# A change to a kernel

A Trainium2 kernel in raw Bass. Each change is traced through the code before it is run; then its result is given, and at the end why.

## The inputs

The reference program's inputs, by name, type and shape:

~~~text
x: float32 [128, 64, 256]
cond_256: float32 [128, 64]
L0_cond_weight: float32 [256]
L0_cond_bias: float32 [256]
L0_cond_lin_w: float32 [256, 64]
L0_cond_lin_b: float32 [256]
L1_cond_attn_gamma_w: float32 [256, 64]
L1_cond_attn_beta_w: float32 [256, 64]
L1_cond_W_q: float32 [256, 256]
L1_cond_W_k: float32 [256, 256]
L1_cond_W_v: float32 [256, 256]
L1_cond_W_o: float32 [256, 256]
L1_cond_attn_alpha_w: float32 [256, 64]
L1_cond_ffn_gamma_w: float32 [256, 64]
L1_cond_ffn_beta_w: float32 [256, 64]
L1_cond_gate_w: float32 [1024, 256]
L1_cond_hidden_w: float32 [1024, 256]
L1_cond_out_w: float32 [256, 1024]
L1_cond_out_b: float32 [256]
L1_cond_ffn_alpha_w: float32 [256, 64]
~~~

## The kernel

This version passes the check below. Parts that the changes do not touch are left out, as marked.

~~~python
from contextlib import ExitStack
import concourse.bass as bass
from concourse import mybir
ALU = mybir.AluOpType
ACT = mybir.ActivationFunctionType
F32 = mybir.dt.float32
F32R = mybir.dt.float32r
AX_X = mybir.AxisListType.X
P = 128
BATCH, SEQ, D = 128, 64, 256
HEADS, DH, HID, COND = 16, 16, 1024, 64
TOKENS = BATCH * SEQ
KT = D // P
HT = HID // P
BLK = 512
TILES = BLK // P
NBLK = TOKENS // BLK
PART = BLK // 2
PSEQ = PART // SEQ
NPART = 2 * NBLK
HALF = P // 2
NC = 4
VW = 2 * DH
SCALE = (HEADS / D) ** 0.5
LN_EPS, RMS_EPS = 1e-5, 1e-6
SHIFT, A_GAMMA, A_BETA, A_ALPHA, F_GAMMA, F_BETA, F_ALPHA = range(7)
# ... lines 27 to 38 stand in the diff
            return ctx.enter_context(nc.sbuf_tensor(name, shape, dt))
        def sem(name):
            return ctx.enter_context(nc.semaphore(name))
# ... lines 42 to 48 stand in the diff
        vecs = sb("vecs", [P, 4, KT])
        w_sq = sb("w_sq", [P, KT])
        ident = sb("ident", [P, P])
        mean_col = sb("mean_col", [P, 1])
        minus_half = sb("minus_half", [P, TILES])
        mask = sb("mask", [P, 4])
        pair = sb("pair", [P, 4])
        w_hi = sb("w_hi", [P, 4, KT, D], F32R)
        w_lo = sb("w_lo", [P, 4, KT, D], F32R)
# ... lines 58 to 60 left out
        xin = [sb(f"xin{i}", [P, TILES, D]) for i in range(2)]
        stats = sb("stats", [P, TILES, 6])
        merge = sb("merge", [P, 5, TILES])
# ... lines 64 to 70 stand in the diff
        q_heads = sb("q_heads", [P, 2, KT, PSEQ, 2 * SEQ])
        k_heads = sb("k_heads", [P, 2, KT, PSEQ, 2 * SEQ])
        v_diag = sb("v_diag", [P, 2, PSEQ, 2 * NC, VW])
        least = [sb(f"least{i}", [P, 8]) for i in range(2)]
        row_sum = [sb(f"row_sum{i}", [P, 8]) for i in range(2)]
        inv_sum = [sb(f"inv_sum{i}", [P, 8]) for i in range(2)]
        probs = [sb(f"probs{i}", [P, 8 * SEQ]) for i in range(2)]
        probsT = [sb(f"probsT{i}", [P, NC * P]) for i in range(2)]
        att_hi = sb("att_hi", [P, 2, PART], F32R)
# ... lines 80 to 86 stand in the diff
        tanh = sb("tanh", [P, BLK])
        late = sb("late", [P, 4 * BLK])
# ... lines 89 to 91 left out
        prod, act_gate = late[:, 2 * BLK:3 * BLK], late[:, 3 * BLK:4 * BLK]
        ffn_raw = [x_res[:, 3:5].rearrange("p b k c -> p (b k c)"), late[:]]
# ... lines 94 to 100 stand in the diff
        w_hi_made, w_lo_made, pairs_made = sem("w_hi_made"), sem("w_lo_made"), sem("pairs_made")
        ffn_hi_made, ffn_lo_made = sem("ffn_hi_made"), sem("ffn_lo_made")
# ... lines 103 to 120 stand in the diff
        out_mm, gated_f_made, y_made = sem("out_mm"), sem("gated_f_made"), sem("y_made")
        block = ctx.enter_context(nc.Block())
        def is_part(m):
            return 0 <= m < NPART
        def is_seq(g):
# ... lines 126 to 131 stand in the diff
            return mod[:, row, kt, m * PSEQ:(m + 1) * PSEQ].unsqueeze(2).broadcast_to([P, PSEQ, SEQ])
        def block_mod(row, kt, b):
            return mod[:, row, kt, 2 * b * PSEQ:2 * (b + 1) * PSEQ].unsqueeze(2).broadcast_to([P, 2 * PSEQ, SEQ])
        def by_seq(ap):
            return ap.rearrange("p (s t) -> p s t", t=SEQ)
        def kt_by_seq(ap):
            return ap.rearrange("p k (s t) -> p k s t", t=SEQ)
        def res_part(m):
            return x_res[:, m // 2 % RES, :, m % 2 * PART:(m % 2 + 1) * PART]
        def work_parts():
            return work.rearrange("p (k c) -> p k c", k=KT)
# ... lines 143 to 147 left out
        def _(sp):
# ... lines 149 to 151 left out
            def store(b):
                for mt in range(KT):
                    sp.wait_ge(y_made, 2 * b + mt + 1)
# ... lines 155 to 179 stand in the diff
                sp.wait_ge(stored[i], 16 * KT * len(range(i, NBLK, RES)))
        @block.tensor
        def _(pe):
# ... lines 183 to 186 left out
            def modulation():
                for i in range(7 * KT):
                    row, kt = i // KT, i % KT
                    mm = pe.matmul(bank[i // 4][:, (i % 4) * P:(i % 4 + 1) * P],
# ... lines 191 to 205 stand in the diff
                        mm = three_pass(work[:, mt * PART:(mt + 1) * PART], w_hi[:, w, kt, mt * P:(mt + 1) * P],
                                        w_lo[:, w, kt, mt * P:(mt + 1) * P], xn_hi[:, kt], xn_lo[:, kt],
                                        kt == 0, kt == KT - 1)
                return mm
            def keys(m):
# ... lines 211 to 225 stand in the diff
                        mm = three_pass(work[:, t * D:(t + 1) * D], xn_hi[:, kt, tok], xn_lo[:, kt, tok],
                                        w_hi[:, WV, kt], w_lo[:, WV, kt], kt == 0, kt == KT - 1)
# ... lines 228 to 286 stand in the diff
                        mm = pe.matmul(score_bank[half][:, mt * P:(mt + 1) * P], q_heads[rows, m % 2, mt, j],
# ... lines 288 to 297 stand in the diff
                mm.then_inc(probs_turned, 1)
            def times_values(g):
                m, j = g // PSEQ, g % PSEQ
                if j == 0:
                    pe.wait_ge(v_out, m + 1)
# ... lines 303 to 312 left out
            def up(out, which, f):
                b, t = f // HT, f % HT
                for kt in range(KT):
                    cols = slice(kt * HID + t * P, kt * HID + (t + 1) * P)
                    mm = three_pass(out, ffn_hi[:, which, cols], ffn_lo[:, which, cols], xf_hi[b % 2][:, kt],
                                    xf_lo[b % 2][:, kt], kt == 0, kt == KT - 1)
                return mm
            def gate(f):
                if f == 0:
                    pe.wait_ge(ffn_lo_made, WCHUNK)
                if f % HT == 0:
# ... lines 324 to 333 stand in the diff
                pe.wait_ge(prod_lo_made, f + 1)
                if t == 0 and b >= 1:
                    pe.wait_ge(gated_f_made, 2 * b)
                for mt in range(KT):
                    cols = slice(t * D + mt * P, t * D + (mt + 1) * P)
# ... lines 339 to 373 stand in the diff
                if t == 0:
# ... lines 375 to 381 left out
            def merge_stats(b):
# ... lines 383 to 386 left out
                dve.tensor_tensor(merge[:, 2], stats[:, :, 2], stats[:, :, 5], ALU.add).then_inc(merged, 1)
                dve.wait_ge(merged, 2 * b + 1)
                dve.tensor_scalar(mean[b % 2][:], merge[:, 0], 0.5, None, ALU.mult)
                dve.scalar_tensor_tensor(out=merge[:, 3], in0=merge[:, 1], scalar=0.25, in1=merge[:, 1],
                                         op0=ALU.mult, op1=ALU.mult)
# ... lines 392 to 397 stand in the diff
                    dve.wait_ge(shift_made, 3)
                if b == 3:
                    dve.wait_ge(ffn_lo_made, WCHUNK)
                if m % 2 == 0 and b >= RES:
# ... lines 402 to 416 stand in the diff
                                  ALU.add).then_inc(sum_made, 1)
                dve.wait_ge(sum_made, g + 1)
                if g >= 2:
                    dve.wait_ge(probs_made, g - 1)
                dve.reciprocal(inv_sum[g % 2][:], row_sum[g % 2][:]).then_inc(inv_sum_made, 1)
            def attended_lo(m):
                dve.wait_ge(att_hi_made, m + 1)
                dve.tensor_tensor(kt_by_seq(att_lo[:]), out_bank.rearrange("p (s h t) -> p h s t", h=2, t=SEQ),
                                  kt_by_seq(att_hi[:].bitcast(F32)), ALU.subtract).then_inc(att_lo_made, 1)
            def gate_attention(m):
                dve.wait_ge(wo_mm, m + 1)
                if m >= 1:
# ... lines 429 to 456 stand in the diff
                cols = slice(i * PART, (i + 1) * PART)
                dve.tensor_tensor(xf_lo[b % 2][:, :, cols], normed_f[:], xf_hi[b % 2][:, :, cols].bitcast(F32),
                                  ALU.subtract).then_inc(lo_f, 1)
            def activate(f):
                dve.wait_ge(tanh_made, f + 1)
                if f >= 1:
                    dve.wait_ge(prod_made, f)
                dve.scalar_tensor_tensor(out=act_gate, in0=tanh[:], scalar=1.0, in1=gate_bank,
                                         op0=ALU.add, op1=ALU.mult).then_inc(act_made, 1)
# ... lines 466 to 471 left out
            def product_lo(f):
                dve.wait_ge(prod_hi_made, f + 1)
                if f >= 2:
                    dve.wait_ge(out_mm, f - 1)
                dve.tensor_tensor(prod_lo[f % 2][:], prod, prod_hi[f % 2][:].bitcast(F32), ALU.subtract
                                  ).then_inc(prod_lo_made, 1)
            def gate_ffn(b):
# ... lines 479 to 481 left out
                for mt in range(KT):
                    dve.scalar_tensor_tensor(out=by_seq(gated_f[:, mt]), in0=by_seq(y_bank[mt]),
                                             scalar=vecs[:, OUT_B, mt:mt + 1], in1=block_mod(F_ALPHA, mt, b),
                                             op0=ALU.add, op1=ALU.mult).then_inc(gated_f_made, 1)
            def split_ffn_weights(c):
                dve.wait_ge(ffn_hi_made, c + 1)
# ... lines 488 to 493 stand in the diff
            def by_half(g):
# ... lines 495 to 506 stand in the diff
                op = dve.tensor_scalar(mod[:, SHIFT, kt], mod[:, SHIFT, kt], vecs[:, LN_B, kt:kt + 1],
                                       vecs[:, LN_W, kt:kt + 1], ALU.add, ALU.mult)
            op.then_inc(shift_made, 1)
            dve.wait_ge(shift_made, 2)
# ... lines 511 to 548 stand in the diff
        def _(act):
# ... lines 550 to 561 stand in the diff
                if m >= 1:
                    act.wait_ge(v_mm, m)
                act.activation(xn_hi[:], normed_a[:], ACT.Copy).then_inc(hi_a, 1)
            def split_hi_f(m):
                b, i = m // 2, m % 2
                act.wait_ge(xn_f, m + 1)
                if b >= 2:
                    act.wait_ge(hidden_mm, HT * (b - 1))
                act.activation(xf_hi[b % 2][:, :, i * PART:(i + 1) * PART], normed_f[:], ACT.Copy).then_inc(hi_f, 1)
            def heads_out(heads, m, side):
                for a in range(2):
                    op = act.activation(heads[:, m % 2, :, :, a * SEQ:(a + 1) * SEQ], kt_by_seq(work_parts()),
                                        ACT.Copy, scale=pair[:, side + a:side + a + 1])
# ... lines 575 to 585 stand in the diff
                if m >= 2:
                    act.wait_ge(attended, PSEQ * (m - 1))
                for s in range(2):
                    for ho in range(2):
                        src = work[s * HALF:(s + 1) * HALF].rearrange("p (t c w) -> p t c w", t=2, w=VW)
                        dst = v_diag[ho * HALF:(ho + 1) * HALF, m % 2].rearrange("p (t s) c w -> p t s c w", s=2)
                        op = act.activation(dst[:, :, s, :, ho * DH:(ho + 1) * DH],
# ... lines 593 to 605 stand in the diff
                    act.wait_ge(attended, g - 1)
                act.activation(probsT[g % 2][:], turn_bank, ACT.Copy).then_inc(probsT_out, 1)
            def attended_hi(m):
                act.wait_ge(attended, PSEQ * (m + 1))
# ... lines 610 to 623 left out
            def split_ffn_weights(c):
                if c % 8 == 0:
                    act.wait_ge(ffn_loaded, 32 + 2 * c)
                act.activation(ffn_cols(ffn_hi, c), raw_cols(c), ACT.Copy,
                               scale=1.0 if c < 8 else 0.5).then_inc(ffn_hi_made, 1)
            def grouped(g):
                return w_hi[:, WQ:WK + 1].rearrange("p w k d -> p (w k d)").rearrange(
# ... lines 631 to 637 stand in the diff
                               bias=vecs[:, LIN_B, kt:kt + 1])
            act.activation(mod[:, 1].rearrange("p k s -> p (k s)"), bank[0][:, 2 * P:4 * P], ACT.Copy)
            for i in range(1, 4):
                width = min(4 * P, 7 * KT * P - 4 * P * i)
# ... lines 642 to 680 stand in the diff
        def _(pool):
# ... lines 682 to 693 stand in the diff
                    pool.wait_ge(lo_a, m)
                pool.tensor_tensor(kt_by_seq(normed_a[:]), kt_by_seq(res_part(m)), part_mod(A_GAMMA, m), ALU.mult
                                   ).then_inc(gamma_a, 1)
            def apply_beta_a(m):
                pool.wait_ge(scaled_a, m + 1)
                pool.tensor_tensor(kt_by_seq(normed_a[:]), kt_by_seq(normed_a[:]), part_mod(A_BETA, m), ALU.add
                                   ).then_inc(xn_a, 1)
            def split_lo_a(m):
                pool.wait_ge(hi_a, m + 1)
                pool.tensor_tensor(xn_lo[:], normed_a[:], xn_hi[:].bitcast(F32), ALU.subtract).then_inc(lo_a, 1)
            def apply_gamma_f(m):
                pool.wait_ge(resid_made, m + 1)
                if m >= 1:
                    pool.wait_ge(lo_f, m)
                pool.tensor_tensor(kt_by_seq(normed_f[:]), kt_by_seq(res_part(m)), part_mod(F_GAMMA, m), ALU.mult
                                   ).then_inc(gamma_f, 1)
# ... lines 710 to 713 left out
            def normalise_tokens(b, t):
                if t == 0:
                    pool.wait_ge(rstd_made, b + 1)
                op = pool.tensor_scalar(xin[b % 2][:, t], xin[b % 2][:, t], mean[b % 2][:, t:t + 1],
                                        rstd[b % 2][:, t:t + 1], ALU.subtract, ALU.mult)
                if t % 2 == 1:
                    op.then_inc(x_normed, 1)
            def normalise_probs(g):
                pool.wait_ge(inv_sum_made, g + 1)
                by_head = probs[g % 2][:].rearrange("p (h k) -> p h k", k=SEQ)
                pool.tensor_tensor(by_head, by_head, inv_sum[g % 2][:].unsqueeze(2).broadcast_to([P, 8, SEQ]), ALU.mult
                                   ).then_inc(probs_made, 1)
# ... lines 726 to 734 left out
            pool.memset(minus_half[:], -0.5).then_inc(consts_set, 1)
# ... lines 736 to 768 stand in the diff
    import numpy as np
# ... lines 770 to 805 left out
~~~

## The check

Each version is built for the chip and then run in the instruction-level simulator with its race detector on. The run must end, and the outputs must be finite and agree with the reference within bounds. A version can fail by a data race, a semaphore race, a deadlock, NaN or inf, wrong values, a read of memory that it has not written, or a refusal by the build. The simulator fills memory that was never written with NaN and refuses most reads of bytes that still belong to an earlier tile.

## Change 1, to the kernel above

~~~diff
--- before.py
+++ after.py
@@ -27,12 +27,12 @@
 WQ, WK, WV, WO = range(4)
 LN_W, LN_B, LIN_B, OUT_B = range(4)
 RES = 5
-FFN_AT = 14
-FIRST_SLOT = -16
+FFN_AT = 15
+FIRST_SLOT = -8
 LAST_SLOT = FFN_AT + HT * NBLK + 2
 FFN_TILES = HT * NBLK
 WCHUNK = 12
-SPLIT_AT = -8
+SPLIT_AT = -3
 def conditioned_block(nc, x, cond_t, mod_w, feat_vecs, attn_w, gate_w, hidden_w, out_w, identity, head_mask, out_t):
     with ExitStack() as ctx:
         def sb(name, shape, dt=F32):
@@ -42,7 +42,7 @@
         psum = ctx.enter_context(nc.psum_tensor("psum", [P, 8, BLK], F32))
         bank = [psum[:, i] for i in range(8)]
         gate_bank, hidden_bank, y_bank = bank[0], bank[1], bank[2:4]
-        score_bank, turn_bank, norm_bank = bank[4:6], bank[4], bank[5]
+        score_bank, turn_bank, norm_bank = bank[4:6], bank[0], bank[1]
         out_bank, work = bank[6], bank[7]
         scores = psum[:, 4:6, 0:KT * 2 * SEQ].rearrange("p g (h k) -> p g h k", k=SEQ)
         mod = sb("mod", [P, 7, KT, BATCH])
@@ -64,7 +64,8 @@
         mean = [sb(f"mean{i}", [P, TILES]) for i in range(2)]
         rstd = [sb(f"rstd{i}", [P, TILES]) for i in range(2)]
         squares_a = sb("squares_a", [P, KT, PART])
-        mean_sq_a = sb("mean_sq_a", [P, 2])
+        square_sum_a = sb("square_sum_a", [P, PART])
+        mean_sq = sb("mean_sq", [P, 4])
         normed_a = sb("normed_a", [P, KT, PART])
         xn_hi = sb("xn_hi", [P, KT, PART], F32R)
         xn_lo = sb("xn_lo", [P, KT, PART], F32R)
@@ -80,7 +81,7 @@
         att_lo = sb("att_lo", [P, 2, PART], F32R)
         gated_a = sb("gated_a", [P, KT, PART])
         squares_f = sb("squares_f", [P, KT, PART])
-        mean_sq_f = sb("mean_sq_f", [P, 2])
+        square_sum_f = sb("square_sum_f", [P, PART])
         normed_f = sb("normed_f", [P, KT, PART])
         xf_hi = [sb(f"xf_hi{i}", [P, KT, BLK], F32R) for i in range(2)]
         xf_lo = [sb(f"xf_lo{i}", [P, KT, BLK], F32R) for i in range(2)]
@@ -94,7 +95,8 @@
         w_raw = q_heads[:].rearrange("p a b c d -> p (a b c d)")
         mod_stage = k_heads[0:COND].rearrange("p a b c d -> p (a b c d)")
         cond_sb = probs[0]
-        loaded, ffn_loaded = sem("loaded"), sem("ffn_loaded")
+        loaded, mod_loaded, attn_loaded = sem("loaded"), sem("mod_loaded"), sem("attn_loaded")
+        ffn_loaded = sem("ffn_loaded")
         x_loaded = [sem(f"x_loaded{i}") for i in range(2)]
         stored = [sem(f"stored{i}") for i in range(RES)]
         consts_set, v_cleared = sem("consts_set"), sem("v_cleared")
@@ -103,18 +105,19 @@
         mod_mm, mod_out, shift_made = sem("mod_mm"), sem("mod_out"), sem("shift_made")
         stats_made, merged, var_made, rstd_made = sem("stats_made"), sem("merged"), sem("var_made"), sem("rstd_made")
         x_normed, x_turned, res_made = sem("x_normed"), sem("x_turned"), sem("res_made")
-        squared_a, ms_mm_a, ms_out_a, inv_a = sem("squared_a"), sem("ms_mm_a"), sem("ms_out_a"), sem("inv_a")
-        spread_a, gamma_a, scaled_a, xn_a = sem("spread_a"), sem("gamma_a"), sem("scaled_a"), sem("xn_a")
+        squared_a, sq_sum_a, squared_f, sq_sum_f = sem("squared_a"), sem("sq_sum_a"), sem("squared_f"), sem("sq_sum_f")
+        ms_mm, ms_out, inv_made, inv_spread = sem("ms_mm"), sem("ms_out"), sem("inv_made"), sem("inv_spread")
+        gamma_a, scaled_a, xn_a = sem("gamma_a"), sem("scaled_a"), sem("xn_a")
         hi_a, lo_a = sem("hi_a"), sem("lo_a")
         k_mm, k_out, q_mm, q_out, v_mm, v_out = (sem("k_mm"), sem("k_out"), sem("q_mm"), sem("q_out"),
                                                  sem("v_mm"), sem("v_out"))
-        scored, least_made, exp_made = sem("scored"), sem("least_made"), sem("exp_made")
+        scored, least_made, centred = sem("scored"), sem("least_made"), sem("centred")
+        scores_read, exp_made = sem("scores_read"), sem("exp_made")
         sum_made, inv_sum_made, probs_made = sem("sum_made"), sem("inv_sum_made"), sem("probs_made")
         probs_turned, probsT_out, attended = sem("probs_turned"), sem("probsT_out"), sem("attended")
         att_hi_made, att_lo_made, wo_mm = sem("att_hi_made"), sem("att_lo_made"), sem("wo_mm")
         gated_a_made, resid_made = sem("gated_a_made"), sem("resid_made")
-        squared_f, ms_mm_f, ms_out_f, inv_f = sem("squared_f"), sem("ms_mm_f"), sem("ms_out_f"), sem("inv_f")
-        spread_f, gamma_f, scaled_f, xn_f = sem("spread_f"), sem("gamma_f"), sem("scaled_f"), sem("xn_f")
+        gamma_f, scaled_f, xn_f = sem("gamma_f"), sem("scaled_f"), sem("xn_f")
         hi_f, lo_f = sem("hi_f"), sem("lo_f")
         gate_mm, tanh_made, act_made, hidden_mm = sem("gate_mm"), sem("tanh_made"), sem("act_made"), sem("hidden_mm")
         prod_made, prod_hi_made, prod_lo_made = sem("prod_made"), sem("prod_hi_made"), sem("prod_lo_made")
@@ -126,6 +129,12 @@
             return 0 <= g < BATCH
         def is_tile(f):
             return 0 <= f < FFN_TILES
+        def wide(g):
+            return g < FFN_AT
+        def is_group(grp):
+            return is_part(grp + 2) or is_part(grp - 2)
+        def norm_cols(grp, n):
+            return slice(0 if is_part(grp + 2) else 2 * n, 4 * n if is_part(grp - 2) else 2 * n)
         def part_mod(row, m):
             return mod[:, row, :, m * PSEQ:(m + 1) * PSEQ].unsqueeze(3).broadcast_to([P, KT, PSEQ, SEQ])
         def kt_mod(row, kt, m):
@@ -155,25 +164,26 @@
                     sp.dma_start(out_t[mt * P:(mt + 1) * P, b * BLK:(b + 1) * BLK], x_res[:, b % RES, mt]
                                  ).then_inc(stored[b % RES], 16)
             load_x(0)
-            sp.dma_start(cond_sb[0:COND, 0:BATCH], cond_t).then_inc(loaded, 16)
+            sp.dma_start(cond_sb[0:COND, 0:BATCH], cond_t).then_inc(mod_loaded, 16)
             sp.dma_start(mod_stage[:, 0:7 * D].rearrange("p (w d) -> p w d", d=D),
-                         mod_w.rearrange("w c d -> c w d")).then_inc(loaded, 16)
+                         mod_w.rearrange("w c d -> c w d")).then_inc(mod_loaded, 16)
+            sp.dma_start(ident[:], identity).then_inc(loaded, 16)
             sp.dma_start(vecs[:], feat_vecs).then_inc(loaded, 16)
-            sp.dma_start(ident[:], identity).then_inc(loaded, 16)
             sp.dma_start(mask[:], head_mask).then_inc(loaded, 16)
             sp.dma_start(w_raw.rearrange("p (w k d) -> p w k d", w=4, k=KT),
-                         attn_w.rearrange("w (k p) d -> p w k d", p=P)).then_inc(loaded, 16)
+                         attn_w.rearrange("w (k p) d -> p w k d", p=P)).then_inc(attn_loaded, 16)
             load_x(1)
             for i, w in enumerate((gate_w, hidden_w)):
                 sp.dma_start(ffn_raw[i].rearrange("p (k h) -> p k h", k=KT),
                              w.rearrange("(k p) h -> p k h", p=P)).then_inc(ffn_loaded, 16)
-            sp.wait_ge(ffn_lo_made, 4)
-            sp.dma_start(ffn_raw[0].rearrange("p (t d) -> p t d", t=HT),
-                         out_w.rearrange("(t p) d -> p t d", p=P)).then_inc(ffn_loaded, 16)
             for b in range(2, NBLK + 6):
                 if b < NBLK:
                     sp.wait_ge(x_turned, 2 * (b - 2) + 2)
                     load_x(b)
+                if b == 2:
+                    sp.wait_ge(ffn_lo_made, 4)
+                    sp.dma_start(ffn_raw[0].rearrange("p (t d) -> p t d", t=HT),
+                                 out_w.rearrange("(t p) d -> p t d", p=P)).then_inc(ffn_loaded, 16)
                 if b >= 6:
                     store(b - 6)
             for i in range(RES):
@@ -191,15 +201,45 @@
                                    mod_stage[:, row * D + kt * P:row * D + (kt + 1) * P],
                                    cond_sb[0:COND, 0:BATCH], start=True, stop=True)
                 mm.then_inc(mod_mm, 1)
+            def norm_bank_read(j, grp):
+                if j == 0 and is_part(grp + 2):
+                    pe.wait_ge(res_made, 2 * (grp + 2) + 2)
+                if j == 1 and is_group(grp):
+                    pe.wait_ge(ms_out, grp + 3)
+                if j == 2 and is_part(grp + 2):
+                    pe.wait_ge(scaled_a, grp + 3)
+                if j == 2 and is_part(grp - 2):
+                    pe.wait_ge(scaled_f, grp - 1)
+            def norm_bank_free(s):
+                norm_bank_read((s - 1) % PSEQ, (s - 1) // PSEQ)
+                if s - FFN_AT >= 1:
+                    pe.wait_ge(prod_made, min(s - FFN_AT, FFN_TILES))
             def turn_x(m):
                 pe.wait_ge(x_normed, m + 1)
-                if m >= 2:
-                    pe.wait_ge(v_out, m - 1)
                 for i in range(2):
                     for kt in range(KT):
-                        mm = pe.transpose(work[:, kt * PART + i * P:kt * PART + (i + 1) * P],
+                        mm = pe.transpose(norm_bank[:, kt * PART + i * P:kt * PART + (i + 1) * P],
                                           xin[m // 2 % 2][:, m % 2 * 2 + i, kt * P:(kt + 1) * P], ident[:])
                 mm.then_inc(x_turned, 1)
+            def mean_squares(grp):
+                if is_part(grp + 2):
+                    pe.wait_ge(sq_sum_a, grp + 3)
+                    for i in range(2):
+                        mm = pe.matmul(norm_bank[:, i:i + 1], square_sum_a[:, i * P:(i + 1) * P], mean_col[:],
+                                       start=True, stop=True)
+                if is_part(grp - 2):
+                    pe.wait_ge(sq_sum_f, grp - 1)
+                    for i in range(2):
+                        mm = pe.matmul(norm_bank[:, 2 + i:3 + i], square_sum_f[:, i * P:(i + 1) * P], mean_col[:],
+                                       start=True, stop=True)
+                mm.then_inc(ms_mm, 1)
+            def spread_inverses(grp):
+                pe.wait_ge(inv_made, grp + 3)
+                cols = norm_cols(grp, 1)
+                for i in range(cols.start, cols.stop):
+                    mm = pe.transpose(norm_bank[:, i * P:(i + 1) * P], mean_sq[:, i:i + 1].broadcast_to([P, P]),
+                                      ident[:])
+                mm.then_inc(inv_spread, 1)
             def project(w, m):
                 for mt in range(KT):
                     for kt in range(KT):
@@ -211,15 +251,16 @@
                 if m == 0:
                     pe.wait_ge(w_lo_made, 3)
                 pe.wait_ge(lo_a, m + 1)
-                pe.wait_ge(res_made, 2 * min(m + 2, NPART))
+                if m >= 3:
+                    pe.wait_ge(gated_a_made, m - 2)
+                elif m >= 1:
+                    pe.wait_ge(v_out, m)
                 project(WK, m).then_inc(k_mm, 1)
             def queries(m):
                 pe.wait_ge(k_out, m + 1)
                 project(WQ, m).then_inc(q_mm, 1)
             def values(m):
                 pe.wait_ge(q_out, m + 1)
-                if m >= 2:
-                    pe.wait_ge(gated_a_made, m - 1)
                 for t in range(2):
                     tok = slice(t * P, (t + 1) * P)
                     for kt in range(KT):
@@ -228,59 +269,21 @@
                 mm.then_inc(v_mm, 1)
             def attention_out(m):
                 pe.wait_ge(att_lo_made, m + 1)
-                if m + 2 < NPART:
-                    pe.wait_ge(q_out, m + 3)
-                elif m + 2 == NPART:
-                    pe.wait_ge(v_out, NPART)
-                else:
-                    pe.wait_ge(gated_a_made, NPART - 1)
+                pe.wait_ge(v_out, min(m + 3, NPART))
+                if m + 3 > NPART:
+                    pe.wait_ge(gated_a_made, m)
                 for mt in range(KT):
                     for hh in range(2):
                         mm = three_pass(work[:, mt * PART:(mt + 1) * PART], w_hi[:, WO, hh, mt * P:(mt + 1) * P],
                                         w_lo[:, WO, hh, mt * P:(mt + 1) * P], att_hi[:, hh], att_lo[:, hh],
                                         hh == 0, hh == 1)
                 mm.then_inc(wo_mm, 1)
-            def mean_square(squares):
-                for i in range(2):
-                    for kt in range(KT):
-                        mm = pe.matmul(norm_bank[:, i:i + 1], squares[:, kt, i * P:(i + 1) * P], mean_col[:],
-                                       start=(kt == 0), stop=(kt == KT - 1))
-                return mm
-            def spread(mean_sq):
-                for i in range(2):
-                    mm = pe.transpose(norm_bank[:, i * P:(i + 1) * P], mean_sq[:, i:i + 1].broadcast_to([P, P]),
-                                      ident[:])
-                return mm
-            def norm_step(j, grp):
-                if j == 0 and is_part(grp - 2):
-                    pe.wait_ge(inv_f, grp - 1)
-                    spread(mean_sq_f).then_inc(spread_f, 1)
-                if j == 1 and is_part(grp + 2):
-                    pe.wait_ge(squared_a, grp + 3)
-                    mean_square(squares_a).then_inc(ms_mm_a, 1)
-                if j == 2 and is_part(grp + 2):
-                    pe.wait_ge(inv_a, grp + 3)
-                    spread(mean_sq_a).then_inc(spread_a, 1)
-                if j == 3 and is_part(grp - 1):
-                    pe.wait_ge(squared_f, grp)
-                    mean_square(squares_f).then_inc(ms_mm_f, 1)
-            def norm_bank_read(j, grp):
-                if j == 0 and is_part(grp - 2):
-                    pe.wait_ge(scaled_f, grp - 1)
-                if j == 1 and is_part(grp + 2):
-                    pe.wait_ge(ms_out_a, grp + 3)
-                if j == 2 and is_part(grp + 2):
-                    pe.wait_ge(scaled_a, grp + 3)
-                if j == 3 and is_part(grp - 1):
-                    pe.wait_ge(ms_out_f, grp)
             def score(g):
                 m, j = g // PSEQ, g % PSEQ
                 if j == 0:
                     pe.wait_ge(q_out, m + 1)
                 if g >= 1:
-                    pe.wait_ge(exp_made, g)
-                if g >= 2:
-                    pe.wait_ge(probsT_out, g - 1)
+                    pe.wait_ge(scores_read, g)
                 for mt in range(KT):
                     for half in range(2):
                         rows = slice(half * HALF, (half + 1) * HALF)
@@ -288,10 +291,11 @@
                                        k_heads[rows, m % 2, mt, j], start=True, stop=True)
                 mm.then_inc(scored, 1)
             def turn_probs(g):
-                pe.wait_ge(exp_made, min(g + 2, BATCH))
                 pe.wait_ge(probs_made, g + 1)
-                if g == BATCH - 1:
+                if g >= 1:
                     pe.wait_ge(probsT_out, g)
+                if g + 2 - FFN_AT >= 1:
+                    pe.wait_ge(act_made, g + 2 - FFN_AT)
                 for c in range(NC):
                     at = c % 2 * 2 + c // 2
                     mm = pe.transpose(turn_bank[:, c * P:(c + 1) * P], probs[g % 2][:, at * P:(at + 1) * P], ident[:])
@@ -324,10 +328,13 @@
                     pe.wait_ge(lo_f, 2 * (f // HT) + 2)
                 if f >= 1:
                     pe.wait_ge(act_made, f)
+                if is_seq(f + FFN_AT - 2):
+                    pe.wait_ge(probsT_out, f + FFN_AT - 1)
                 up(gate_bank, 0, f).then_inc(gate_mm, 1)
             def hidden(f):
                 if f >= 1:
                     pe.wait_ge(prod_made, f)
+                norm_bank_read((f + FFN_AT) % PSEQ, (f + FFN_AT) // PSEQ)
                 up(hidden_bank, 1, f).then_inc(hidden_mm, 1)
             def down(f):
                 b, t = f // HT, f % HT
@@ -339,35 +346,39 @@
                     mm = three_pass(y_bank[mt], ffn_hi[:, 2, cols], ffn_lo[:, 2, cols], prod_hi[f % 2][:],
                                     prod_lo[f % 2][:], t == 0, t == HT - 1)
                 mm.then_inc(out_mm, 1)
-            pe.wait_ge(loaded, 16 * 6)
+            pe.wait_ge(mod_loaded, 16 * 2)
+            modulation()
+            pe.wait_ge(loaded, 16 * 3)
             pe.wait_ge(consts_set, 1)
-            modulation()
+            pe.wait_ge(mod_out, 1)
             for s in range(FIRST_SLOT, LAST_SLOT):
                 grp, j, f = s // PSEQ, s % PSEQ, s - FFN_AT
-                norm_bank_read((s - 1) % PSEQ, (s - 1) // PSEQ)
+                if is_seq(s - 2):
+                    turn_probs(s - 2)
+                norm_bank_free(s)
+                if j == 0 and is_part(grp + 2):
+                    turn_x(grp + 2)
+                if j == 1 and is_group(grp):
+                    mean_squares(grp)
+                if j == 2 and is_group(grp):
+                    spread_inverses(grp)
+                if is_seq(s - 3):
+                    times_values(s - 3)
                 if is_seq(s):
                     score(s)
+                if j == 0 and is_part(grp + 1):
+                    keys(grp + 1)
+                if j == 1 and is_part(grp + 1):
+                    queries(grp + 1)
+                if j == 2 and is_part(grp + 1):
+                    values(grp + 1)
+                if j == 3 and is_part(grp - 1):
+                    attention_out(grp - 1)
                 if is_tile(f):
                     gate(f)
-                if j == 0 and is_part(grp + 2):
-                    turn_x(grp + 2)
-                if j == 1 and is_part(grp + 1):
-                    queries(grp + 1)
-                if j == 2 and is_part(grp - 1):
-                    attention_out(grp - 1)
-                if j == 3 and is_part(grp + 1):
-                    values(grp + 1)
-                if is_tile(f):
                     hidden(f)
-                if is_seq(s - 1):
-                    turn_probs(s - 1)
-                norm_step(j, grp)
                 if is_tile(f - 1):
                     down(f - 1)
-                if is_seq(s - 1):
-                    times_values(s - 1)
-                if j == 0 and is_part(grp + 1):
-                    keys(grp + 1)
         @block.vector
         def _(dve):
             def token_stats(b, t):
@@ -392,6 +403,11 @@
                 dve.tensor_scalar(merge[:, 4], merge[:, 2], 1.0 / D, LN_EPS, ALU.mult, ALU.add).then_inc(merged, 1)
                 dve.wait_ge(merged, 2 * b + 2)
                 dve.tensor_tensor(rstd[b % 2][:], merge[:, 3], merge[:, 4], ALU.add).then_inc(var_made, 1)
+            def normalise_first(t):
+                op = dve.tensor_scalar(xin[0][:, t], xin[0][:, t], mean[0][:, t:t + 1], rstd[0][:, t:t + 1],
+                                       ALU.subtract, ALU.mult)
+                if t % 2 == 1:
+                    op.then_inc(x_normed, 1)
             def make_residual(m):
                 b = m // 2
                 if m == 0:
@@ -402,15 +418,22 @@
                     dve.wait_ge(stored[b % RES], 16 * KT * (b // RES))
                 dve.wait_ge(x_turned, m + 1)
                 for kt in range(KT):
-                    dve.scalar_tensor_tensor(out=by_seq(res_part(m)[:, kt]), in0=by_seq(work_parts()[:, kt]),
+                    dve.scalar_tensor_tensor(out=by_seq(res_part(m)[:, kt]), in0=by_seq(norm_bank[:, kt * PART:(kt + 1) * PART]),
                                              scalar=w_sq[:, kt:kt + 1], in1=kt_mod(SHIFT, kt, m),
                                              op0=ALU.mult, op1=ALU.add).then_inc(res_made, 1)
             def find_least(g):
                 dve.wait_ge(scored, g + 1)
                 if g >= 2:
-                    dve.wait_ge(exp_made, g - 1)
+                    dve.wait_ge(scores_read, g - 1)
                 dve.tensor_reduce(least[g % 2][:].rearrange("p (g h) -> p g h", g=2), scores, AX_X, ALU.min
                                   ).then_inc(least_made, 1)
+            def centre(g):
+                dve.wait_ge(least_made, g + 1)
+                if g >= 2:
+                    dve.wait_ge(probs_turned, g - 1)
+                dve.tensor_tensor(probs[g % 2][:].rearrange("p (g h k) -> p g h k", g=2, k=SEQ), scores,
+                                  least[g % 2][:].rearrange("p (g h) -> p g h", g=2).unsqueeze(3)
+                                  .broadcast_to([P, 2, 4, SEQ]), ALU.subtract).then_inc(scores_read, 1)
             def invert_sums(g):
                 dve.wait_ge(exp_made, g + 1)
                 dve.tensor_reduce(row_sum[g % 2][:], probs[g % 2][:].rearrange("p (h k) -> p h k", k=SEQ), AX_X,
@@ -429,28 +452,24 @@
                     dve.wait_ge(resid_made, m)
                 dve.tensor_tensor(kt_by_seq(gated_a[:]), kt_by_seq(work_parts()), part_mod(A_ALPHA, m), ALU.mult
                                   ).then_inc(gated_a_made, 1)
-            def scale_by_rms(normed):
+            def mean_squares_out(grp):
+                dve.wait_ge(ms_mm, grp + 3)
+                if grp >= -1:
+                    dve.wait_ge(inv_spread, grp + 2)
+                cols = norm_cols(grp, 1)
+                dve.tensor_scalar(mean_sq[:, cols], norm_bank[:, cols], RMS_EPS, None, ALU.add).then_inc(ms_out, 1)
+            def scale_by_rms(normed, first):
                 return dve.tensor_tensor(normed[:], normed[:],
-                                         norm_bank[:, 0:PART].unsqueeze(1).broadcast_to([P, KT, PART]), ALU.mult)
-            def norm_step(j, grp):
-                if j == 0 and is_part(grp - 2):
-                    dve.wait_ge(spread_f, grp - 1)
-                    dve.wait_ge(gamma_f, grp - 1)
-                    scale_by_rms(normed_f).then_inc(scaled_f, 1)
-                if j == 1 and is_part(grp + 2):
-                    dve.wait_ge(ms_mm_a, grp + 3)
-                    if grp + 2 >= 1:
-                        dve.wait_ge(spread_a, grp + 2)
-                    dve.tensor_scalar(mean_sq_a[:], norm_bank[:, 0:2], RMS_EPS, None, ALU.add).then_inc(ms_out_a, 1)
-                if j == 2 and is_part(grp + 2):
-                    dve.wait_ge(spread_a, grp + 3)
-                    dve.wait_ge(gamma_a, grp + 3)
-                    scale_by_rms(normed_a).then_inc(scaled_a, 1)
-                if j == 3 and is_part(grp - 1):
-                    dve.wait_ge(ms_mm_f, grp)
-                    if grp >= 2:
-                        dve.wait_ge(spread_f, grp - 1)
-                    dve.tensor_scalar(mean_sq_f[:], norm_bank[:, 0:2], RMS_EPS, None, ALU.add).then_inc(ms_out_f, 1)
+                                         norm_bank[:, first:first + PART].unsqueeze(1).broadcast_to([P, KT, PART]),
+                                         ALU.mult)
+            def scale_a(m):
+                dve.wait_ge(inv_spread, m + 1)
+                dve.wait_ge(gamma_a, m + 1)
+                scale_by_rms(normed_a, 0).then_inc(scaled_a, 1)
+            def scale_f(m):
+                dve.wait_ge(inv_spread, m + 5)
+                dve.wait_ge(gamma_f, m + 1)
+                scale_by_rms(normed_f, PART).then_inc(scaled_f, 1)
             def ffn_split_lo(m):
                 b, i = m // 2, m % 2
                 dve.wait_ge(hi_f, m + 1)
@@ -488,6 +507,14 @@
                 dve.scalar_tensor_tensor(out=ffn_cols(ffn_lo, c), in0=raw_cols(c), scalar=1.0 if c < 8 else 0.5,
                                          in1=ffn_cols(ffn_hi, c).bitcast(F32), op0=ALU.mult, op1=ALU.subtract
                                          ).then_inc(ffn_lo_made, 1)
+            def split_attention_weights():
+                dve.wait_ge(w_hi_made, 3)
+                for g in range(2):
+                    dve.tensor_tensor(grouped(w_lo, g), by_half(g), grouped(w_hi, g).bitcast(F32), ALU.subtract
+                                      ).then_inc(w_lo_made, 1)
+                dve.tensor_tensor(w_lo[:, WV:WO + 1].rearrange("p w k d -> p (w k d)"), w_raw[:, WV * KT * D:],
+                                  w_hi[:, WV:WO + 1].rearrange("p w k d -> p (w k d)").bitcast(F32), ALU.subtract
+                                  ).then_inc(w_lo_made, 1)
             def grouped(split, g):
                 return split[:, WQ:WK + 1].rearrange("p w k d -> p (w k d)").rearrange(
                     "p (m g a c) -> p m g a c", g=2, a=2, c=2 * DH)[:, :, g]
@@ -495,12 +522,15 @@
                 return w_raw[:, 0:WV * KT * D].rearrange("p (m a g c) -> p m a g c", g=2, a=2, c=2 * DH)[:, :, :, g]
             for t in range(TILES):
                 token_stats(0, t)
-            dve.wait_ge(loaded, 16 * 6)
+            dve.wait_ge(loaded, 16 * 3)
             dve.tensor_tensor(pair[:, 0:2], mask[:, 0:2], mask[:, 2:4], ALU.add)
             dve.tensor_tensor(pair[:, 2:4], mask[:].rearrange("p (a b) -> p a b", a=2)[:, :, 0],
                               mask[:].rearrange("p (a b) -> p a b", a=2)[:, :, 1], ALU.add).then_inc(pairs_made, 1)
             dve.wait_ge(pairs_made, 1)
             dve.tensor_tensor(w_sq[:], vecs[:, LN_W], vecs[:, LN_W], ALU.mult).then_inc(shift_made, 1)
+            dve.wait_ge(rstd_made, 1)
+            for t in range(TILES):
+                normalise_first(t)
             dve.tensor_scalar(pair[:, 2:4], pair[:, 2:4], -SCALE, None, ALU.mult).then_inc(pairs_made, 1)
             dve.wait_ge(mod_out, 1)
             for kt in range(KT):
@@ -511,38 +541,40 @@
             for kt in range(KT):
                 op = dve.tensor_scalar(mod[:, SHIFT, kt], mod[:, SHIFT, kt], vecs[:, LN_B, kt:kt + 1], None, ALU.add)
             op.then_inc(shift_made, 1)
-            dve.wait_ge(w_hi_made, 3)
-            for g in range(2):
-                dve.tensor_tensor(grouped(w_lo, g), by_half(g), grouped(w_hi, g).bitcast(F32), ALU.subtract
-                                  ).then_inc(w_lo_made, 1)
-            dve.tensor_tensor(w_lo[:, WV:WO + 1].rearrange("p w k d -> p (w k d)"), w_raw[:, WV * KT * D:],
-                              w_hi[:, WV:WO + 1].rearrange("p w k d -> p (w k d)").bitcast(F32), ALU.subtract
-                              ).then_inc(w_lo_made, 1)
             for s in range(FIRST_SLOT, LAST_SLOT):
                 grp, j, f = s // PSEQ, s % PSEQ, s - FFN_AT
+                if is_tile(f - 1):
+                    product_lo(f - 1)
+                if j == 0 and is_part(grp + 2):
+                    make_residual(grp + 2)
+                if j == 1 and is_group(grp):
+                    mean_squares_out(grp)
+                if j == 2 and is_part(grp - 2):
+                    scale_f(grp - 2)
+                if j == 2 and is_part(grp + 2):
+                    scale_a(grp + 2)
                 if is_seq(s):
                     find_least(s)
-                if is_tile(f - 1):
-                    product_lo(f - 1)
+                    if wide(s):
+                        centre(s)
                 if f >= HT + 1 and (f - 1) % HT == 0:
                     gate_ffn((f - 1) // HT - 1)
-                if j == 0 and is_part(grp + 2):
-                    make_residual(grp + 2)
-                if j == 1 and is_part(grp - 1):
+                if j == 2 and is_part(grp - 1):
                     attended_lo(grp - 1)
-                if is_tile(f):
-                    activate(f)
-                if j == 2 and is_part(grp - 1):
+                if j == 3 and is_part(grp - 2):
+                    ffn_split_lo(grp - 2)
+                if j == 3 and is_part(grp - 1):
                     gate_attention(grp - 1)
-                if j == 1 and is_part(grp - 2):
-                    ffn_split_lo(grp - 2)
-                if is_seq(s):
-                    invert_sums(s)
+                if s == FIRST_SLOT:
+                    split_attention_weights()
                 if grp % 2 == 0 and 1 <= (grp + 4) // 2 < NBLK:
                     token_stats((grp + 4) // 2, j)
                 if is_tile(f):
+                    activate(f)
+                if is_seq(s):
+                    invert_sums(s)
+                if is_tile(f):
                     product(f)
-                norm_step(j, grp)
                 if 0 <= s - SPLIT_AT < WCHUNK:
                     split_ffn_weights(s - SPLIT_AT)
         @block.scalar
@@ -550,12 +582,12 @@
             def square_a(m):
                 act.wait_ge(res_made, 2 * m + 2)
                 if m >= 1:
-                    act.wait_ge(ms_mm_a, m)
+                    act.wait_ge(sq_sum_a, m)
                 act.activation(squares_a[:], res_part(m), ACT.Square).then_inc(squared_a, 1)
             def square_f(m):
                 act.wait_ge(resid_made, m + 1)
                 if m >= 1:
-                    act.wait_ge(ms_mm_f, m)
+                    act.wait_ge(sq_sum_f, m)
                 act.activation(squares_f[:], res_part(m), ACT.Square).then_inc(squared_f, 1)
             def split_hi_a(m):
                 act.wait_ge(xn_a, m + 1)
@@ -575,11 +607,15 @@
                 return op
             def keys_out(m):
                 act.wait_ge(k_mm, m + 1)
+                if m == 0:
+                    act.wait_ge(w_lo_made, 3)
                 if m >= 2:
                     act.wait_ge(scored, PSEQ * (m - 1))
                 heads_out(k_heads, m, 0).then_inc(k_out, 1)
             def queries_out(m):
                 act.wait_ge(q_mm, m + 1)
+                if m >= 2:
+                    act.wait_ge(scored, PSEQ * (m - 1))
                 heads_out(q_heads, m, 2).then_inc(q_out, 1)
             def values_out(m):
                 act.wait_ge(v_mm, m + 1)
@@ -593,13 +629,17 @@
                                             src[:, :, :, ho * DH:(ho + 1) * DH], ACT.Copy)
                 op.then_inc(v_out, 1)
             def exponentials(g):
+                if wide(g):
+                    act.wait_ge(scores_read, g + 1)
+                    act.activation(probs[g % 2][:], probs[g % 2][:], ACT.Exp, scale=-1.0).then_inc(exp_made, 1)
+                    return
                 act.wait_ge(least_made, g + 1)
                 if g >= 2:
                     act.wait_ge(probs_turned, g - 1)
                 for h in range(8):
                     op = act.activation(probs[g % 2][:, h * SEQ:(h + 1) * SEQ], scores[:, h // 4, h % 4], ACT.Exp,
                                         bias=least[g % 2][:, h:h + 1], scale=-1.0)
-                op.then_inc(exp_made, 1)
+                op.then_inc(scores_read, 1)
             def probs_out(g):
                 act.wait_ge(probs_turned, g + 1)
                 if g >= 2:
@@ -631,7 +671,9 @@
                     "p (m g a c) -> p m g a c", g=2, a=2, c=2 * DH)[:, :, g]
             def by_half(g):
                 return w_raw[:, 0:WV * KT * D].rearrange("p (m a g c) -> p m a g c", g=2, a=2, c=2 * DH)[:, :, :, g]
-            act.wait_ge(loaded, 16 * 6)
+            act.wait_ge(consts_set, 1)
+            act.activation(probsT[0][:, 0:1], mean_col[:], ACT.Tanh)
+            act.wait_ge(loaded, 16 * 3)
             act.wait_ge(mod_mm, 1)
             for kt in range(KT):
                 act.activation(mod[:, SHIFT, kt], bank[0][:, kt * P:(kt + 1) * P], ACT.Tanh,
@@ -642,39 +684,39 @@
                 op = act.activation(mod[:].rearrange("p w k s -> p (w k s)")[:, 4 * P * i:4 * P * i + width],
                                     bank[i][:, 0:width], ACT.Copy)
             op.then_inc(mod_out, 1)
+            act.wait_ge(attn_loaded, 16)
             for g in range(2):
                 act.activation(grouped(g), by_half(g), ACT.Copy).then_inc(w_hi_made, 1)
             act.activation(w_hi[:, WV:WO + 1].rearrange("p w k d -> p (w k d)"), w_raw[:, WV * KT * D:], ACT.Copy
                            ).then_inc(w_hi_made, 1)
             act.wait_ge(v_cleared, 1)
             act.wait_ge(pairs_made, 2)
-            act.wait_ge(w_lo_made, 3)
             for s in range(FIRST_SLOT, LAST_SLOT):
                 grp, j, f = s // PSEQ, s % PSEQ, s - FFN_AT
-                if j == 1 and is_part(grp + 1):
-                    keys_out(grp + 1)
-                if j == 1 and is_part(grp - 1):
+                if is_seq(s - 2):
+                    probs_out(s - 2)
+                if j == 0 and is_part(grp - 2):
+                    square_f(grp - 2)
+                if j == 0 and is_part(grp + 2):
+                    square_a(grp + 2)
+                if j == 2 and is_part(grp - 1):
                     attended_hi(grp - 1)
-                if j == 3 and is_part(grp - 1):
-                    square_f(grp - 1)
                 if is_seq(s):
                     exponentials(s)
                 if is_tile(f):
                     half_tanh(f)
-                if j == 1 and is_part(grp - 2):
-                    split_hi_f(grp - 2)
-                if is_seq(s - 1):
-                    probs_out(s - 1)
-                if j == 0 and is_part(grp + 2):
-                    square_a(grp + 2)
+                if j == 0 and is_part(grp + 1):
+                    keys_out(grp + 1)
                 if j == 1 and is_part(grp + 1):
                     queries_out(grp + 1)
-                if j == 3 and is_part(grp + 1):
+                if j == 2 and is_part(grp - 2):
+                    split_hi_f(grp - 2)
+                if j == 2 and is_part(grp + 1):
                     values_out(grp + 1)
+                if j == 2 and is_part(grp + 2):
+                    split_hi_a(grp + 2)
                 if is_tile(f):
                     product_hi(f)
-                if j == 3 and is_part(grp + 2):
-                    split_hi_a(grp + 2)
                 if 0 <= s - SPLIT_AT < WCHUNK:
                     split_ffn_weights(s - SPLIT_AT)
         @block.gpsimd
@@ -682,12 +724,21 @@
             def token_rstd(b):
                 pool.wait_ge(var_made, b + 1)
                 pool.tensor_tensor(rstd[b % 2][:], rstd[b % 2][:], minus_half[:], ALU.pow).then_inc(rstd_made, 1)
-            def inverse_a(m):
-                pool.wait_ge(ms_out_a, m + 1)
-                pool.tensor_tensor(mean_sq_a[:], mean_sq_a[:], minus_half[:, 0:2], ALU.pow).then_inc(inv_a, 1)
-            def inverse_f(m):
-                pool.wait_ge(ms_out_f, m + 1)
-                pool.tensor_tensor(mean_sq_f[:], mean_sq_f[:], minus_half[:, 0:2], ALU.pow).then_inc(inv_f, 1)
+            def inverse_rms(grp):
+                pool.wait_ge(ms_out, grp + 3)
+                cols = norm_cols(grp, 1)
+                pool.tensor_tensor(mean_sq[:, cols], mean_sq[:, cols], minus_half[:, cols], ALU.pow
+                                   ).then_inc(inv_made, 1)
+            def sum_squares_a(m):
+                pool.wait_ge(squared_a, m + 1)
+                if m >= 1:
+                    pool.wait_ge(ms_mm, m)
+                pool.tensor_tensor(square_sum_a[:], squares_a[:, 0], squares_a[:, 1], ALU.add).then_inc(sq_sum_a, 1)
+            def sum_squares_f(m):
+                pool.wait_ge(squared_f, m + 1)
+                if m >= 1:
+                    pool.wait_ge(ms_mm, m + 4)
+                pool.tensor_tensor(square_sum_f[:], squares_f[:, 0], squares_f[:, 1], ALU.add).then_inc(sq_sum_f, 1)
             def apply_gamma_a(m):
                 pool.wait_ge(res_made, 2 * m + 2)
                 if m >= 1:
@@ -736,33 +787,32 @@
             pool.memset(v_diag[:], 0.0).then_inc(v_cleared, 1)
             pool.wait_ge(consts_set, 1)
             token_rstd(0)
-            for t in range(TILES):
-                normalise_tokens(0, t)
             pool.wait_ge(mod_out, 1)
             for s in range(FIRST_SLOT, LAST_SLOT):
                 grp, j, f = s // PSEQ, s % PSEQ, s - FFN_AT
+                if is_seq(s - 1):
+                    normalise_probs(s - 1)
                 if j == 0 and is_part(grp - 2):
-                    inverse_f(grp - 2)
-                if j == 1 and is_part(grp - 2):
+                    sum_squares_f(grp - 2)
+                if j == 0 and is_part(grp + 2):
+                    sum_squares_a(grp + 2)
+                    apply_gamma_a(grp + 2)
+                if j == 0 and is_part(grp - 2):
+                    apply_gamma_f(grp - 2)
+                if j == 1 and is_group(grp):
+                    inverse_rms(grp)
+                if j == 2 and is_part(grp - 2):
                     apply_beta_f(grp - 2)
                 if j == 2 and is_part(grp + 2):
-                    inverse_a(grp + 2)
+                    apply_beta_a(grp + 2)
                 if j == 3 and is_part(grp + 2):
-                    apply_beta_a(grp + 2)
+                    split_lo_a(grp + 2)
                 if j == 0 and grp % 2 == 1 and 1 <= (grp + 3) // 2 < NBLK:
                     token_rstd((grp + 3) // 2)
                 if grp % 2 == 1 and 1 <= (grp + 3) // 2 < NBLK:
                     normalise_tokens((grp + 3) // 2, j)
-                if j == 0 and is_part(grp + 2):
-                    apply_gamma_a(grp + 2)
-                if is_seq(s):
-                    normalise_probs(s)
-                if j == 2 and is_part(grp - 1):
+                if j == 3 and is_part(grp - 1):
                     add_attention(grp - 1)
-                if j == 3 and is_part(grp - 1):
-                    apply_gamma_f(grp - 1)
-                if j == 3 and is_part(grp + 2):
-                    split_lo_a(grp + 2)
                 if f >= HT + 1 and (f - 1) % HT == 0:
                     add_ffn((f - 1) // HT - 1)
 def kernel(**inputs):
~~~

### Trace

**Step 1. The hunks in order.**
- Constants: `FFN_AT` 14 to 15, `FIRST_SLOT` -16 to -8, `SPLIT_AT` -8 to -3.
- PSUM: `turn_bank` moves to bank 0 (shared with `gate_bank`) and `norm_bank` to bank 1 (shared with `hidden_bank`).
- SBUF: `square_sum_a`, `square_sum_f` and one `mean_sq` [P, 4] replace the two `mean_sq_*` tiles.
- Semaphores: `mod_loaded`, `attn_loaded`, merged `ms_mm`/`ms_out`/`inv_made`/`inv_spread`, `sq_sum_*`, `centred`, `scores_read`.
- Helpers: `wide`, `is_group`, `norm_cols`.
- SP: loads split over semaphores; the `out_w` load moves into b == 2.
- PE: `norm_bank_free`, `mean_squares`, `spread_inverses`; new waits in keys, values, `attention_out`, `score`, `turn_probs`, gate and hidden; reordered loop.
- DVE: `normalise_first`, `centre`, grouped norm steps, weight split inside the first slot.
- ACT: square waits, `exponentials` with a wide branch and a changed increment, a dummy Tanh, reordered loop.
- Pool: `sum_squares_*`, `inverse_rms`, reordered loop.

**Step 2. Does the start still order its loads?** PE waits `mod_loaded` 32 for `cond_sb` and `mod_stage`, then `loaded` 48 for `ident`, `vecs` and `mask`. All increments of each semaphore are awaited together, so full counts are used. ACT waits `attn_loaded` 16 before it reads `w_raw`. `modulation` writes banks 0 to 3 (14 tiles, four a bank), and PE waits `mod_out` 1 before `turn_x` writes bank 1. The load order holds.

**Step 3. Who writes the first `x_normed`?** DVE `normalise_first` increments twice, after `rstd_made` 1. Pool adds later ones from `normalise_tokens(1, 1)` at slot -3, behind `rstd_made` 2, which needs `var_made` 2, issued on DVE after `normalise_first`. The two incrementers are ordered.

**Step 4. First trips, slots -8 to -4.** Slot -8 (grp -2, j 0): `turn_x(0)`, `make_residual(0)`, `square_a(0)`, `sum_squares_a(0)`. DVE then runs `split_attention_weights`, which needs `w_hi_made` 3, issued by ACT before its loop. Slot -7: `mean_squares(-2)` waits `sq_sum_a` 1; `mean_squares_out(-2)` waits `ms_mm` 1; Pool `inverse_rms(-2)` waits `ms_out` 1. Slot -6: the spread waits `inv_made` 1 and `scale_a(0)` waits `inv_spread` 1. At slot -5 `norm_bank_free` waits `scaled_a` 1, so bank 1 is free at slot -4. `keys(0)` at slot -4 waits `lo_a` 1, from Pool at slot -5. No cycle appears.

**Step 5. The merged counters.** `is_group` holds for grp -2 up to NPART + 1 without a gap, so grp + 3 numbers the rounds. `scale_f(m)` with m = grp - 2 waits m + 5 = grp + 3. `norm_cols` gives 0:2, 0:4 or 2:4, within `minus_half`'s four columns. For the F sums `ms_mm` m + 4 is the preceding round. These counts agree.

**Step 6. Staging aliases.** `k_heads` holds `mod_stage` and `q_heads` holds `w_raw`; `keys_out(0)` waits `w_lo_made` 3, and `queries_out(0)` follows it on ACT. `ffn_raw[0]` covers `x_res` 3 and 4. Chunk 11 is split at slot 8, and `make_residual(6)` (b = 3, slot 16) waits `ffn_lo_made` 12. SP's wait for `ffn_lo_made` 4 is met at slot 0, after `load_x(2)`, which needs only `x_turned` 2. No overlap is left open.

**Step 7. Work bank 7.** `keys(m)` for m >= 3 waits `gated_a_made` m - 2, made at j 3 of the previous group. `attention_out(m)` waits `v_out` m + 3, from `values` one slot earlier. Both are reachable. Lines inside `times_values` that guard `out_bank` are left out.

**Step 8. Wide sequences, g = 0 to 14.** `centre(g)` writes `probs[g % 2]` after `probs_turned` g - 1 and increments `scores_read`. ACT waits `scores_read` g + 1, exponentiates in place and does `.then_inc(exp_made, 1)`. `invert_sums(g)` waits `exp_made` g + 1. For g = 0: `scores_read` 1, `exp_made` 1, and the sum proceeds. After g = 14 both semaphores stand at 15. `turn_probs(s - 2)` needs `probs_made` from Pool's preceding slot. This regime runs.

**Step 9. First narrow sequence, g = 15.** `wide(15)` is 15 < 15, false. DVE runs `find_least(15)` without `centre`. ACT takes the second path: `least_made` 16, `probs_turned` 14, eight activations, then `op.then_inc(scores_read, 1)`. This takes `scores_read` to 16. Who raises `exp_made` to 16? The old `op.then_inc(exp_made, 1)` was removed here, and its only remaining increment stands before the `return` of the wide branch. `exp_made` stays at 15.

**Step 10. Who waits for it?** `invert_sums(15)` is an unchanged DVE line: `dve.wait_ge(exp_made, g + 1)`, that is 16. DVE calls it in slot 15 for `is_seq(15)`. Could another engine supply it? `probs_out`, whose lines are printed, increments `probsT_out`; `half_tanh` sits in left-out lines unaffected by the diff, and in the passing code the one increment per sequence came from `exponentials`. The wait is never met. DVE stops, so `inv_sum_made` stays at 15; Pool's `normalise_probs(15)` in slot 16 waits for 16 and stops; PE's `turn_probs(15)` in slot 17 waits `probs_made` 16, if it gets that far. PE stops earlier, in slot 16 at the latest: `norm_bank_free(16)` wants `prod_made` 1, which DVE makes in `product(0)`, after `invert_sums(15)`.

**Step 11. Does `scores_read` having two incrementers race first?** DVE raises it 15 times, ACT from the 16th. ACT's increment follows `least_made` 16, which follows `scored` 16, and `score(15)` waits `scores_read` 15. A wait for 16 can be met only by ACT's increment. It is ordered.

**Step 12. Bank 0 at the handover.** `gate(0)` in slot 15 waits `is_seq(13)`: `probsT_out` 14, so `turn_probs(13)` has been read. `turn_probs(14)` in slot 16 waits `act_made` 1, and `activate(0)` precedes `invert_sums(15)` on DVE. Bank 0 is protected.

**Step 13. Weighing.** No race or unwritten read was found before slot 15. The missing `exp_made` increment for g >= 15 is certain on every schedule and stops DVE in slot 15, then all engines. The forecast is a hang.

Verdict before the run: it deadlocks (chance of passing: 2 in 100).

### Result

The version deadlocked.

~~~text
DeadlockException: Deadlock detected!
simulate(): machine quiescent with 8 timeline(s) still parked — deadlock:
  Core 0: DVE is stuck at I-8753 (TensorReduce, kernel.py:439): exp_made (Sem151) is 15 and must be >= 16. Everything found on this core that adds to it has run; ACT I-11939 (Activation, kernel.py:634) is the last in program order.
  Core 0: SP is stuck at I-71 (DMACopy, kernel.py:159): x_turned (Sem126) is 6 and must be >= 8. PE I-836 (Matmult, kernel.py:221) would add 1, but comes 4 instructions after I-832, where PE is stuck; 25 more instructions would add to it.
  Core 0: ACT is stuck at I-11967 (Activation, kernel.py:663): prod_made (Sem172) is 0 and must be >= 1. DVE I-8759 (TensorTensor, kernel.py:490) would add 1, but comes 4 instructions after I-8753, where DVE is stuck; 127 more instructions would add to it.
  Core 0: PL is stuck at I-15141 (TensorTensor, kernel.py:775): inv_sum_made (Sem153) is 15 and must be >= 16. DVE I-8756 (Reciprocal, kernel.py:444) would add 1, but comes 2 instructions after I-8753, where DVE is stuck; 112 more instructions would add to it.
  Core 0: PE is stuck at I-832 (EventSemaphore, just before kernel.py:221): prod_made (Sem172) is 0 and must be >= 1. DVE I-8759 (TensorTensor, kernel.py:490) would add 1, but comes 4 instructions after I-8753, where DVE is stuck; 127 more instructions would add to it.
~~~

## Trying a fix

Steps 9 and 10 found this fault: `exp_made` is 15 and must be 16 for DVE's reduce in `invert_sums(15)`, because the narrow branch raises only `scores_read`. That count already follows the eight exponentials, so the one remaining waiter can use it for narrow sequences.

~~~diff
--- before.py
+++ after.py
@@ -436,5 +436,5 @@
                                   .broadcast_to([P, 2, 4, SEQ]), ALU.subtract).then_inc(scores_read, 1)
             def invert_sums(g):
-                dve.wait_ge(exp_made, g + 1)
+                dve.wait_ge(exp_made if wide(g) else scores_read, g + 1)
                 dve.tensor_reduce(row_sum[g % 2][:], probs[g % 2][:].rearrange("p (h k) -> p h k", k=SEQ), AX_X,
                                   ALU.add).then_inc(sum_made, 1)
~~~

For g = 15 the narrow branch raises `scores_read` to 16 after its last exponential, which releases `invert_sums(15)`; later sequences count on from there. A later increment comes after the counted one on ACT, so the count is ordered. The printed waits of slots 15 to 17 and the block turnover at slot 24 resolve. The risk left is a second fault in the FFN phase, never yet run, or a left-out waiter of `exp_made`. Chance of passing: 85 in 100.

The patched version passed the check.

The run ends with outputs within bounds; it was not run on a chip. The patch cures the fault: narrow sums wait for the last exponential's own count, with no added order and nothing of the change given up. The forecast's FFN phase "never yet run" is false: PE was stuck in slot 16, past `gate(0)` and `hidden(0)`, and DVE past `activate(0)`. `centred` stays declared without a printed use.

## Why change 1 failed

The rule comes from the code and the message: a wait whose count no remaining increment can supply never ends. Before the change one branch served all sequences, and its last activation raised `exp_made`, so the untouched wait in `invert_sums` always had its count. The Trainium skill's page on debugging hangs lists unsatisfiable semaphore waits as a cause of hangs, so a chip would hang too (not run).

The trace in hindsight. Steps 8 to 10 decided it, and they hold. Step 10 also foresaw where Pool and PE would stop. Step 1 is wrong on one point that decided nothing: it lists `values` among the functions with new waits, but the diff only removes a wait there. Step 10's remark on `half_tanh` rested on left-out lines; the message settles it, since everything found that adds to `exp_made` has run. Step 7 left the guards of `out_bank` open, also on left-out lines. The patched version, which differs from the failing one only in the `invert_sums` wait, passes with the orders argued in steps 2 to 7, 11 and 12 in place; that settles their doubts in the simulator only.

To carry over. When a change splits a producer into two regimes and moves one regime's increment to another semaphore, list every wait on the old semaphore and count it at the first trip of the new regime, including waits in lines that the diff leaves alone.
